# A change to a kernel

A Trainium2 kernel in raw Bass. Each change is traced through the code before it is run; then its result is given, and at the end why.

## The inputs

From the reference program:

~~~python
kernel_name = 'mk_xattn_seq_d1_seqx_r4_71cd49'
_drawn_inputs = setup_inputs
def setup_inputs(seed: int=0):
    np.random.seed(seed)
    _w = jnp.asarray
    def _rec_inputs():
        import jax
        import jax.numpy as jnp
        _rk = jax.random.key(seed)
        x = -0.000125 + 0.9999 * jax.random.normal(jax.random.fold_in(_rk, 1), (16, 112, 512), jnp.float32)
        _lenS = 112 - jax.random.randint(jax.random.fold_in(_rk, 7), (16,), 0, max(1, 112 // 4) + 1, jnp.int32)
        _lenS2 = 375 - jax.random.randint(jax.random.fold_in(_rk, 8), (16,), 0, max(1, 375 // 4) + 1, jnp.int32)
        _ctx_1024P = jax.random.normal(jax.random.fold_in(_rk, 11), (16, 16, 256), jnp.float32)
        _ctx_1024c = jax.random.dirichlet(jax.random.fold_in(_rk, 511), 0.3 * jnp.ones((16,), jnp.float32), (16, 375))
        _ctx_1024t = jnp.einsum('bsk,bkd->bsd', _ctx_1024c, _ctx_1024P)
        _ctx_1024t = _ctx_1024t * jax.lax.rsqrt(jnp.mean(jnp.square(_ctx_1024t)) + 1e-12) * 0.953939
        ctx_1024 = 4.13588e-05 + 0.999923 * (_ctx_1024t + 0.3 * jax.random.normal(jax.random.fold_in(_rk, 611), (16, 375, 256), jnp.float32))
        return (x, ctx_1024)
    x, ctx_1024 = _rec_inputs()
    def _L0_xattn_setup():
        import jax, jax.numpy as jnp
        import numpy as np
        EPS = 1e-06
        def _rmsnorm(x, w):
            var = jnp.mean(jnp.square(x), axis=-1, keepdims=True)
            return x * jax.lax.rsqrt(var + EPS) * w
        key = jax.random.key(seed)
        ks = jax.random.split(key, 6)
        B, N, M = (4, 1024, 512)
        d_model, memory_dim = (512, 256)
        hidden_states = jax.random.normal(ks[0], (B, N, d_model), dtype=jnp.float32)
        memory = jax.random.normal(ks[1], (B, M, memory_dim), dtype=jnp.float32)
        W_mem = jax.random.normal(ks[2], (d_model, memory_dim), dtype=jnp.float32) / np.sqrt(memory_dim)
        W_gate = jax.random.normal(ks[3], (d_model, 2 * d_model), dtype=jnp.float32) / np.sqrt(2 * d_model)
        b_gate = jax.random.normal(ks[4], (d_model,), dtype=jnp.float32) * 0.01
        norm_w = jnp.ones((d_model,), dtype=jnp.float32)
        return {'hidden_states': hidden_states, 'memory': memory, 'W_mem': W_mem, 'W_gate': W_gate, 'b_gate': b_gate, 'norm_w': norm_w}
    _L0_xattn_all = _L0_xattn_setup()
    _L0_xattn_in = {k: v for k, v in _L0_xattn_all.items() if k in ('W_mem', 'W_gate', 'b_gate', 'norm_w')}
    del _L0_xattn_all
    return {'x': x, 'ctx_1024': ctx_1024, 'L0_xattn_W_mem': _L0_xattn_in['W_mem'], 'L0_xattn_W_gate': _L0_xattn_in['W_gate'], 'L0_xattn_b_gate': _L0_xattn_in['b_gate'], 'L0_xattn_norm_w': _L0_xattn_in['norm_w']}
def setup_inputs(seed=0):
    import zlib
    import numpy as np
    out = dict(_drawn_inputs(seed))
    spreads = {'L0_xattn_norm_w': (1.0, 0.2)}
    factors = {'L0_xattn_b_gate': 50.776}
    for name, (base, spread) in spreads.items():
        noise = np.random.default_rng([zlib.crc32(name.encode()), seed]).standard_normal(out[name].shape)
        drawn = base * np.exp(spread * noise) if base else spread * noise
        out[name] = jnp.asarray(drawn.astype(out[name].dtype))
    for name, factor in factors.items():
        out[name] = (out[name] * factor).astype(out[name].dtype)
    return out
~~~

## The kernel

This version passes the check below.

~~~python
from contextlib import ExitStack
import concourse.bass as bass
from concourse import mybir
ALU = mybir.AluOpType
ACT = mybir.ActivationFunctionType
AX = mybir.AxisListType
F32 = mybir.dt.float32
F32R = mybir.dt.float32r
P = 128
B, N, M, D, E = 16, 112, 375, 512, 256
GROUP = 4
G = B // GROUP
NG = GROUP * N
KD, KE = D // P, E // P
MT = -(-M // P)
MROWS = [min(P, M - P * t) for t in range(MT)]
SCORE_SCALE = float(D) ** -0.5
EPS = 1e-6
WARM_UP = 8
DVE_OUT = KD - 1
HALVES = [slice(0, NG // 2), slice(NG // 2, NG)]
ALL = slice(0, NG)
def build(nc: bass.Bass, xT, memT, memN, w_mem, w_memT, w_gateT, vecs, outT):
    with ExitStack() as ctx:
        def sb(name, shape, dt=F32):
            return ctx.enter_context(nc.sbuf_tensor(name, shape, dt))
        def bank(name):
            return ctx.enter_context(nc.psum_tensor(name, [P, 512], F32))
        def sem(name):
            return ctx.enter_context(nc.semaphore(name))
        x = sb("x", [P, G, KD, NG])
        x_hi = sb("x_hi", [P, G, KD, NG], F32R)
        x_lo = sb("x_lo", [P, G, KD, NG], F32R)
        wq = sb("wq", [P, KD, E])
        wq_hi = sb("wq_hi", [P, KD, E], F32R)
        wq_lo = sb("wq_lo", [P, KD, E], F32R)
        wc = sb("wc", [P, KE, D])
        wc_hi = sb("wc_hi", [P, KE, D], F32R)
        wc_lo = sb("wc_lo", [P, KE, D], F32R)
        wg = sb("wg", [P, 2 * KD, D])
        wg_hi = sb("wg_hi", [P, KD, D], F32R)
        wg_lo = sb("wg_lo", [P, KD, D], F32R)
        ww_hi = sb("ww_hi", [P, KE, D], F32R)
        ww_lo = sb("ww_lo", [P, KE, D], F32R)
        bw = sb("bw", [P, 2 * KD])
        half_b = sb("half_b", [P, KD])
        ident = sb("ident", [N, N])
        mean_of = sb("mean_of", [P, P])
        mem_t = sb("mem_t", [P, GROUP, KE * M])
        mem_n = sb("mem_n", [P, GROUP, MT * E])
        qT = sb("qT", [P, KE, NG])
        neg_max = sb("neg_max", [P, GROUP])
        row_sum = sb("row_sum", [P, GROUP])
        row_inv = sb("row_inv", [P, GROUP])
        probs = sb("probs", [P, GROUP, M])
        probsT = sb("probsT", [P, 2, MT * N])
        aT_hi = sb("aT_hi", [P, 2, KE, NG], F32R)
        aT_lo = sb("aT_lo", [P, 2, KE, NG], F32R)
        spent = wg[:, KD:].rearrange("p k d -> p (k d)")
        gated = spent[:, 0:2 * NG].rearrange("p (s n) -> p s n", s=2)
        squares = spent[:, 2 * NG:4 * NG].rearrange("p (s n) -> p s n", s=2)
        sq_sum = sb("sq_sum", [P, NG])
        rstd = sb("rstd", [P, NG])
        eps = sb("eps", [P, 1])
        p_scores = bank("p_scores")
        p_probsT = bank("p_probsT")
        p_aT = bank("p_aT")
        p_q0 = bank("p_q0")
        p_logit = [bank("p_logit0"), bank("p_logit1")]
        p_ctx = [bank("p_ctx0"), bank("p_ctx1")]
        p_q = [p_q0, p_aT]
        p_scores_first = [p_scores, p_ctx[0], p_ctx[1], p_logit[1]]
        p_ww = [p_logit[0], p_q0]
        p_probsT_first = [p_probsT, p_scores, p_ctx[0], p_ctx[1]]
        ld_x = [sem(f"ld_x_{g}") for g in range(G)]
        ld_x0 = [sem(f"ld_x0_{k}") for k in range(KD)]
        ld_wq = [sem(f"ld_wq_{k}") for k in range(KD)]
        ld_wc, ld_wg1, ld_wg2, ld_bw = (sem(n) for n in ("ld_wc", "ld_wg1", "ld_wg2", "ld_bw"))
        ld_memT = [sem(f"ld_memT{j}") for j in range(GROUP)]
        ld_memN = [sem(f"ld_memN{j}") for j in range(GROUP)]
        stored = sem("stored")
        zeroed, consts, bias_halved = sem("zeroed"), sem("consts"), sem("bias_halved")
        x0_hi, x0_lo, x1_hi, xs_hi, x1_lo, xs_lo = (sem(n) for n in ("x0_hi", "x0_lo", "x1_hi", "xs_hi", "x1_lo", "xs_lo"))
        wq_hi_ok, wq_lo_ok = sem("wq_hi_ok"), sem("wq_lo_ok")
        wc_hi_ok, wc_lo_ok = sem("wc_hi_ok"), sem("wc_lo_ok")
        wg_hi_ok, wg_lo_ok = sem("wg_hi_ok"), sem("wg_lo_ok")
        ww_made, ww_hi_ok, ww_lo_ok = sem("ww_made"), sem("ww_hi_ok"), sem("ww_lo_ok")
        q_made, q_ready = sem("q_made"), sem("q_ready")
        scores_made, max_made, exp_made, inv_made, probs_ready = (
            sem(n) for n in ("scores_made", "max_made", "exp_made", "inv_made", "probs_ready"))
        probsT_made, probsT_ready = sem("probsT_made"), sem("probsT_ready")
        aT_made, aT_hi_ready, aT_lo_ready = sem("aT_made"), sem("aT_hi_ready"), sem("aT_lo_ready")
        logit_made, ctx_made, tanh_made, gated_made, fused_made, sq_made = (
            sem(n) for n in ("logit_made", "ctx_made", "tanh_made", "gated_made", "fused_made", "sq_made"))
        sq_added, weighted = sem("sq_added"), sem("weighted")
        sq_sum_made, mean_made, log_made, rstd_made, out_made, pool_out_made = (
            sem(n) for n in ("sq_sum_made", "mean_made", "log_made", "rstd_made", "out_made", "pool_out_made"))
        def f32(ap):
            return ap.bitcast(F32)
        block = ctx.enter_context(nc.Block())
        @block.sync
        def _(sp):
            def load_memT(b, j):
                sp.dma_start(mem_t[:, j, :], memT[b]).then_inc(ld_memT[j], 16)
            def load_memN(b, j):
                sp.dma_start(mem_n[:, j, :], memN[b]).then_inc(ld_memN[j], 16)
            for k in range(KD):
                sp.dma_start(wq[:, k], w_mem[:, k]).then_inc(ld_wq[k], 16)
                sp.dma_start(x[:, 0, k], xT[0, :, k]).then_inc(ld_x0[k], 16)
            load_memT(0, 0)
            sp.dma_start(wg[:, KD:], w_gateT[:, KD:]).then_inc(ld_wg2, 16)
            for j in range(1, GROUP):
                load_memT(j, j)
            sp.dma_start(wg[:, 0:KD], w_gateT[:, 0:KD]).then_inc(ld_wg1, 16)
            for j in range(GROUP):
                load_memN(j, j)
            sp.dma_start(wc[:, :, :], w_memT).then_inc(ld_wc, 16)
            sp.dma_start(bw[:, :], vecs).then_inc(ld_bw, 16)
            for g in range(1, G):
                sp.dma_start(x[:, g], xT[g]).then_inc(ld_x[g], 16)
            with sp.Fori(1, G) as g:
                for j in range(GROUP):
                    sp.wait_ge(aT_made, GROUP * g + (j - GROUP + 1))
                    load_memT(GROUP * g + j, j)
                    load_memN(GROUP * g + j, j)
            with sp.Fori(0, G - 1) as g:
                for c in range(KD):
                    if c < DVE_OUT:
                        sp.wait_ge(out_made, DVE_OUT * g + c + 1)
                    else:
                        sp.wait_ge(pool_out_made, (KD - DVE_OUT) * g + c - DVE_OUT + 1)
                    sp.dma_start(outT[g, :, c], x[:, g, c]).then_inc(stored, 16)
            for h, rows in enumerate(HALVES):
                for c in range(KD):
                    if c < DVE_OUT:
                        sp.wait_ge(out_made, DVE_OUT * (G - 1 + h) + c + 1)
                    else:
                        sp.wait_ge(pool_out_made, (KD - DVE_OUT) * (G - 1 + h) + c - DVE_OUT + 1)
                    sp.dma_start(outT[G - 1, :, c, rows], x[:, G - 1, c, rows]).then_inc(stored, 16)
            sp.wait_ge(stored, 16 * KD * (G + 1))
        @block.tensor
        def _(pe):
            def three(out, w_hi, w_lo, m_hi, m_lo, first, last):
                pe.matmul(out, w_hi, m_hi, start=first, stop=False)
                pe.matmul(out, w_lo, m_hi, start=False, stop=False)
                return pe.matmul(out, w_hi, m_lo, start=False, stop=last)
            def q_part(g, e, k):
                return three(p_q[e][:, 0:NG], wq_hi[:, k, e * P:(e + 1) * P], wq_lo[:, k, e * P:(e + 1) * P],
                             x_hi[:, g, k], x_lo[:, g, k], k == 0, k == KD - 1)
            def product_of_weights(e):
                for k in range(KD):
                    mm = pe.matmul(p_ww[e][:, 0:D], wq[:, k, e * P:(e + 1) * P], wg[:, KD + k],
                                   start=(k == 0), stop=(k == KD - 1))
                mm.then_inc(ww_made, 1)
            def score(b, j, into=p_scores):
                pe.wait_ge(ld_memT[j], 16 * (b // GROUP + 1) if isinstance(b, int) else b * 4 + (16 - 4 * j))
                for e in range(KE):
                    mm = pe.matmul(into[0:N, 0:M], qT[:, e, j * N:(j + 1) * N],
                                   mem_t[:, j, e * M:(e + 1) * M], start=(e == 0), stop=(e == KE - 1))
                mm.then_inc(scores_made, 1)
            def transpose_probs(b, j, into=p_probsT):
                pe.wait_ge(probs_ready, b + 1)
                for t in range(MT):
                    mm = pe.transpose(into[0:MROWS[t], t * N:(t + 1) * N],
                                      probs[0:N, j, t * P:t * P + MROWS[t]], ident[:, :])
                mm.then_inc(probsT_made, 1)
            def attend(b, j):
                pe.wait_ge(probsT_ready, b + 1)
                pe.wait_ge(ld_memN[j], 16 * (b // GROUP + 1) if isinstance(b, int) else b * 4 + (16 - 4 * j))
                for e in range(KE):
                    for t in range(MT):
                        mm = pe.matmul(p_aT[:, e * N:(e + 1) * N],
                                       mem_n[0:MROWS[t], j, t * E + e * P:t * E + (e + 1) * P],
                                       probsT[0:MROWS[t], j % 2, t * N:(t + 1) * N],
                                       start=(t == 0), stop=(t == MT - 1))
                mm.then_inc(aT_made, 1)
            def logits_from_x(g, c, ks=range(KD)):
                for k in ks:
                    mm = three(p_logit[c % 2][:, 0:NG], wg_hi[:, k, c * P:(c + 1) * P],
                               wg_lo[:, k, c * P:(c + 1) * P], x_hi[:, g, k], x_lo[:, g, k], k == 0, False)
                return mm
            def logits_from_a(g, c, par):
                for e in range(KE):
                    mm = three(p_logit[c % 2][:, 0:NG], ww_hi[:, e, c * P:(c + 1) * P],
                               ww_lo[:, e, c * P:(c + 1) * P], aT_hi[:, par, e], aT_lo[:, par, e],
                               False, e == KE - 1)
                mm.then_inc(logit_made, 1)
            def context(g, c, par, into=None, rows=ALL):
                into = into or p_ctx[c % 2]
                for e in range(KE):
                    mm = three(into[:, rows], wc_hi[:, e, c * P:(c + 1) * P], wc_lo[:, e, c * P:(c + 1) * P],
                               aT_hi[:, par, e, rows], aT_lo[:, par, e, rows], e == 0, e == KE - 1)
                mm.then_inc(ctx_made, 1)
            def mean_square(count, into=p_logit[1], rows=ALL):
                pe.wait_ge(sq_sum_made, count)
                pe.matmul(into[:, rows], mean_of[:, :], sq_sum[:, rows], start=True, stop=True).then_inc(mean_made, 1)
            pe.wait_ge(consts, 1)
            for _ in range(WARM_UP):
                pe.matmul(p_scores[:, 0:P], mean_of[:, :], mean_of[:, :], start=True, stop=True)
            for k in range(KD):
                pe.wait_ge(wq_lo_ok, k + 1)
                pe.wait_ge(x0_lo, k + 1)
                for e in range(KE):
                    mm = q_part(0, e, k)
                    if k == KD - 1:
                        mm.then_inc(q_made, 1)
            pe.wait_ge(ld_wg2, 16)
            product_of_weights(0)
            pe.wait_ge(q_ready, KE)
            for j in range(GROUP):
                score(j, j, p_scores_first[j])
            product_of_weights(1)
            pe.wait_ge(consts, 2)
            pe.wait_ge(ww_lo_ok, 1)
            for j in range(GROUP + 1):
                if j < GROUP:
                    transpose_probs(j, j, p_probsT_first[j])
                    pe.wait_ge(wg_lo_ok, j + 1)
                    logits_from_x(0, 0, [j])
                if j:
                    if j > 1:
                        pe.wait_ge(aT_lo_ready, j - 1)
                    attend(j - 1, j - 1)
            pe.wait_ge(wc_lo_ok, KE)
            pe.wait_ge(ww_lo_ok, KE)
            with pe.Fori(1, G) as g:
                par = (g + 1) % 2
                pe.wait_ge(xs_lo, g)
                for e in range(KE):
                    if e:
                        pe.wait_ge(aT_lo_ready, GROUP * g)
                    for k in range(KD):
                        mm = q_part(g, e, k)
                    mm.then_inc(q_made, 1)
                for j in range(GROUP):
                    b = GROUP * g + j
                    if j == 0:
                        logits_from_a(g - 1, 0, par)
                        pe.wait_ge(q_ready, KE * g + KE)
                        score(b, j)
                        context(g - 1, 0, par)
                        logits_from_x(g - 1, 1, range(0, KD // 2))
                        transpose_probs(b, j)
                        logits_from_x(g - 1, 1, range(KD // 2, KD))
                    elif j < GROUP - 1:
                        pe.wait_ge(exp_made, b)
                        score(b, j)
                        logits_from_a(g - 1, j, par)
                        if j >= 2:
                            pe.wait_ge(gated_made, KD * g + (j - 1 - KD))
                        context(g - 1, j, par)
                        transpose_probs(b, j)
                        pe.wait_ge(tanh_made, KD * g + (j - KD))
                        logits_from_x(g - 1, j + 1)
                    else:
                        logits_from_a(g - 1, j, par)
                        pe.wait_ge(gated_made, KD * g + (j - 1 - KD))
                        context(g - 1, j, par)
                        pe.wait_ge(exp_made, b)
                        score(b, j)
                        pe.wait_ge(tanh_made, KD * g + (j - KD))
                        logits_from_x(g, 0)
                        transpose_probs(b, j)
                        mean_square(g)
                    pe.wait_ge(aT_lo_ready, b)
                    attend(b, j)
            par = (G - 1) % 2
            first = KD * (G - 1)
            pe.wait_ge(log_made, G - 1)
            logits_from_x(G - 1, 1)
            pe.wait_ge(aT_lo_ready, B)
            for c in range(KD):
                logits_from_a(G - 1, c, par)
                if c >= 2:
                    pe.wait_ge(gated_made, first + c - 1)
                if c < KD - 1:
                    context(G - 1, c, par)
                if 1 <= c < KD - 1:
                    pe.wait_ge(tanh_made, first + c)
                    logits_from_x(G - 1, c + 1)
            for h, rows in enumerate(HALVES):
                if h == 1:
                    pe.wait_ge(gated_made, first + KD - 1)
                context(G - 1, KD - 1, par, p_ctx[(KD - 1 + h) % 2], rows)
            for h, rows in enumerate(HALVES):
                mean_square(G + h, [p_logit[0], p_scores][h], rows)
        @block.scalar
        def _(act):
            def exponentials(b, j, scores=p_scores):
                act.wait_ge(max_made, b + 1)
                nc.scalar.activation(probs[0:N, j], scores[0:N, 0:M], ACT.Exp, bias=neg_max[0:N, j:j + 1],
                                     accum_out=row_sum[0:N, j:j + 1]).then_inc(exp_made, 1)
            def read_q(g):
                for e in range(KE):
                    act.wait_ge(q_made, KE * g + e + 1)
                    nc.scalar.activation(qT[:, e], p_q[e][:, 0:NG], ACT.Copy, scale=SCORE_SCALE).then_inc(q_ready, 1)
            def high_a(b, j, par):
                act.wait_ge(aT_made, b + 1)
                nc.scalar.activation(aT_hi[:, par, :, j * N:(j + 1) * N],
                                     p_aT[:, 0:KE * N].rearrange("p (e n) -> p e n", e=KE),
                                     ACT.Copy).then_inc(aT_hi_ready, 1)
            def tanh(g, c):
                act.wait_ge(logit_made, KD * g + c + 1)
                nc.scalar.activation(gated[:, c % 2], p_logit[c % 2][:, 0:NG], ACT.Tanh, bias=half_b[:, c:c + 1],
                                     scale=0.5).then_inc(tanh_made, 1)
            def square(g, c, h=0, rows=ALL):
                act.wait_ge(fused_made, KD * g + c + h + 1)
                if c >= 2:
                    act.wait_ge(sq_added, (KD - 2) * g + 1)
                nc.scalar.activation(squares[:, c % 2, rows], x[:, g, c, rows], ACT.Square).then_inc(sq_made, 1)
            def weight(g, c, h=0, rows=ALL):
                nc.scalar.activation(x[:, g, c, rows], x[:, g, c, rows], ACT.Copy,
                                     scale=bw[:, KD + c:KD + c + 1]).then_inc(weighted, 1)
            def root(count, mean=p_logit[1], rows=ALL):
                act.wait_ge(mean_made, count)
                nc.scalar.activation(rstd[:, rows], mean[:, rows], ACT.Ln, bias=eps[:, 0:1]).then_inc(log_made, 1)
                act.wait_ge(log_made, count)
                nc.scalar.activation(rstd[:, rows], rstd[:, rows], ACT.Exp, scale=-0.5).then_inc(rstd_made, 1)
            for k in range(KD):
                act.wait_ge(ld_wq[k], 16)
                nc.scalar.activation(wq_hi[:, k], wq[:, k], ACT.Copy).then_inc(wq_hi_ok, 1)
                act.wait_ge(ld_x0[k], 16)
                nc.scalar.activation(x_hi[:, 0, k], x[:, 0, k], ACT.Copy).then_inc(x0_hi, 1)
            read_q(0)
            def high_ww(e):
                act.wait_ge(ww_made, e + 1)
                nc.scalar.activation(ww_hi[:, e], p_ww[e][:, 0:D], ACT.Copy).then_inc(ww_hi_ok, 1)
            high_ww(0)
            for j in range(GROUP):
                exponentials(j, j, p_scores_first[j])
            act.wait_ge(ld_wg1, 16)
            for k in range(KD):
                nc.scalar.activation(wg_hi[:, k], wg[:, k], ACT.Copy).then_inc(wg_hi_ok, 1)
            high_ww(1)
            for j in range(GROUP):
                high_a(j, j, 0)
                if j == 0:
                    act.wait_ge(ld_x[1], 16)
                nc.scalar.activation(x_hi[:, 1, j], x[:, 1, j], ACT.Copy).then_inc(x1_hi, 1)
                if j == 1:
                    act.wait_ge(ld_wc, 16)
                    for e in range(KE):
                        nc.scalar.activation(wc_hi[:, e], wc[:, e], ACT.Copy, scale=0.5).then_inc(wc_hi_ok, 1)
            for g in range(2, G):
                act.wait_ge(ld_x[g], 16)
                nc.scalar.activation(x_hi[:, g], x[:, g], ACT.Copy).then_inc(xs_hi, 1)
            act.wait_ge(bias_halved, 2)
            with act.Fori(1, G) as g:
                read_q(g)
                for j in range(GROUP):
                    b = GROUP * g + j
                    if 0 < j < GROUP - 1:
                        exponentials(b, j)
                        tanh(g - 1, j)
                    else:
                        tanh(g - 1, j)
                        exponentials(b, j)
                    if j < GROUP - 1:
                        high_a(b, j, g % 2)
                        square(g - 1, j)
                        weight(g - 1, j)
                    else:
                        nc.scalar.preload_act_table_set("natural_log_exp_and_others")
                        square(g - 1, j)
                        weight(g - 1, j)
                        root(g)
                        high_a(b, j, g % 2)
            for c in range(KD - 1):
                tanh(G - 1, c)
                square(G - 1, c)
                weight(G - 1, c)
            tanh(G - 1, KD - 1)
            nc.scalar.preload_act_table_set("natural_log_exp_and_others")
            for h, rows in enumerate(HALVES):
                square(G - 1, KD - 1, h, rows)
            for h, rows in enumerate(HALVES):
                weight(G - 1, KD - 1, h, rows)
            for h, rows in enumerate(HALVES):
                root(G + h, [p_logit[0], p_scores][h], rows)
        @block.vector
        def _(dve):
            def low(out, whole, high, ready, done):
                if ready is not None:
                    dve.wait_ge(*ready)
                nc.vector.tensor_tensor(out, whole, f32(high), ALU.subtract).then_inc(done, 1)
            def neg_row_max(b, j, scores=p_scores):
                dve.wait_ge(scores_made, b + 1)
                nc.vector.tensor_reduce(neg_max[0:N, j:j + 1], scores[0:N, 0:M], AX.X, ALU.max,
                                        negate=True).then_inc(max_made, 1)
            def normalise(b, j):
                dve.wait_ge(exp_made, b + 1)
                nc.vector.reciprocal(row_inv[0:N, j:j + 1], row_sum[0:N, j:j + 1]).then_inc(inv_made, 1)
                dve.wait_ge(inv_made, b + 1)
                nc.vector.tensor_scalar(probs[0:N, j], probs[0:N, j], row_inv[0:N, j:j + 1], None,
                                        ALU.mult).then_inc(probs_ready, 1)
            def read_probsT(b, j, bank=p_probsT):
                dve.wait_ge(probsT_made, b + 1)
                full = (MT - 1) * N
                nc.vector.tensor_copy(probsT[:, j % 2, 0:full], bank[:, 0:full])
                nc.vector.tensor_copy(probsT[0:MROWS[-1], j % 2, full:], bank[0:MROWS[-1], full:MT * N])\
                    .then_inc(probsT_ready, 1)
            def low_a(b, j, par):
                dve.wait_ge(aT_hi_ready, b + 1)
                low(aT_lo[:, par, :, j * N:(j + 1) * N], p_aT[:, 0:KE * N].rearrange("p (e n) -> p e n", e=KE),
                    aT_hi[:, par, :, j * N:(j + 1) * N], None, aT_lo_ready)
            def gate_context(g, c, h=0, rows=ALL):
                if not h:
                    dve.wait_ge(tanh_made, KD * g + c + 1)
                dve.wait_ge(ctx_made, KD * g + c + h + 1)
                nc.vector.scalar_tensor_tensor(out=gated[:, c % 2, rows], in0=gated[:, c % 2, rows], scalar=1.0,
                                               in1=p_ctx[(c + h) % 2][:, rows], op0=ALU.add, op1=ALU.mult)\
                    .then_inc(gated_made, 1)
                dve.wait_ge(gated_made, KD * g + c + h + 1)
                nc.vector.tensor_tensor(x[:, g, c, rows], x[:, g, c, rows], gated[:, c % 2, rows], ALU.add)\
                    .then_inc(fused_made, 1)
            def output(g, c, rows=ALL):
                nc.vector.tensor_tensor(x[:, g, c, rows], x[:, g, c, rows], rstd[:, rows], ALU.mult).then_inc(out_made, 1)
            for k in range(KD):
                low(wq_lo[:, k], wq[:, k], wq_hi[:, k], (wq_hi_ok, k + 1), wq_lo_ok)
                low(x_lo[:, 0, k], x[:, 0, k], x_hi[:, 0, k], (x0_hi, k + 1), x0_lo)
            def low_ww(e):
                low(ww_lo[:, e], p_ww[e][:, 0:D], ww_hi[:, e], (ww_hi_ok, e + 1), ww_lo_ok)
            low_ww(0)
            neg_row_max(0, 0, p_scores_first[0])
            for j in range(GROUP):
                if j < GROUP - 1:
                    neg_row_max(j + 1, j + 1, p_scores_first[j + 1])
                normalise(j, j)
            for k in range(KD):
                low(wg_lo[:, k], wg[:, k], wg_hi[:, k], (wg_hi_ok, k + 1), wg_lo_ok)
            for j in range(GROUP + 1):
                if j < GROUP:
                    read_probsT(j, j, p_probsT_first[j])
                if j:
                    low_a(j - 1, j - 1, 0)
                else:
                    low_ww(1)
            for e in range(KE):
                dve.wait_ge(wc_hi_ok, e + 1)
                nc.vector.scalar_tensor_tensor(out=wc_lo[:, e], in0=wc[:, e], scalar=0.5, in1=f32(wc_hi[:, e]),
                                               op0=ALU.mult, op1=ALU.subtract).then_inc(wc_lo_ok, 1)
            dve.wait_ge(ld_bw, 16)
            nc.vector.tensor_scalar(half_b[:, :], bw[:, 0:KD], 0.5, None, ALU.mult).then_inc(bias_halved, 1)
            nc.vector.memset(eps[:, :], EPS).then_inc(bias_halved, 1)
            with dve.Fori(1, G) as g:
                for j in range(GROUP):
                    b = GROUP * g + j
                    if j < GROUP - 1:
                        neg_row_max(b, j)
                        normalise(b, j)
                        gate_context(g - 1, j)
                    else:
                        gate_context(g - 1, j)
                        neg_row_max(b, j)
                        normalise(b, j)
                    read_probsT(b, j)
                    low_a(b, j, g % 2)
                dve.wait_ge(weighted, KD * g)
                dve.wait_ge(rstd_made, g)
                for c in range(DVE_OUT):
                    output(g - 1, c)
            for c in range(KD - 1):
                gate_context(G - 1, c)
            for h, rows in enumerate(HALVES):
                gate_context(G - 1, KD - 1, h, rows)
            for h, rows in enumerate(HALVES):
                dve.wait_ge(sq_added, (KD - 2) * G)
                dve.wait_ge(sq_made, KD * G + h)
                nc.vector.tensor_tensor(sq_sum[:, rows], sq_sum[:, rows], squares[:, (KD - 1) % 2, rows], ALU.add)\
                    .then_inc(sq_sum_made, 1)
            dve.wait_ge(weighted, KD * G + 1)
            for h, rows in enumerate(HALVES):
                dve.wait_ge(rstd_made, G + h)
                for c in range(DVE_OUT):
                    output(G - 1, c, rows)
        @block.gpsimd
        def _(pool):
            nc.gpsimd.memset(mean_of[:, :], 1.0 / D).then_inc(consts, 1)
            nc.gpsimd.memset(ident[:, :], 0.0).then_inc(zeroed, 1)
            pool.wait_ge(zeroed, 1)
            nc.gpsimd.affine_select(out=ident[:, :], in_=ident[:, :], compare_op=ALU.not_equal, fill=1.0, base=0,
                                    pattern=[[-1, N]], channel_multiplier=1).then_inc(consts, 1)
            for k in range(KD):
                pool.wait_ge(x1_hi, k + 1)
                nc.gpsimd.tensor_tensor(x_lo[:, 1, k], x[:, 1, k], f32(x_hi[:, 1, k]), ALU.subtract)\
                    .then_inc(xs_lo if k == KD - 1 else x1_lo, 1)
            for g in range(2, G):
                pool.wait_ge(xs_hi, g - 1)
                nc.gpsimd.tensor_tensor(x_lo[:, g], x[:, g], f32(x_hi[:, g]), ALU.subtract).then_inc(xs_lo, 1)
            def add_squares(g, c):
                pool.wait_ge(sq_made, KD * g + c + 1)
                if c == 1:
                    nc.gpsimd.tensor_tensor(sq_sum[:, :], squares[:, 0], squares[:, 1], ALU.add).then_inc(sq_added, 1)
                else:
                    pool.wait_ge(sq_added, (KD - 2) * g + c - 1)
                    nc.gpsimd.tensor_tensor(sq_sum[:, :], sq_sum[:, :], squares[:, c % 2], ALU.add)\
                        .then_inc(sq_added if c < KD - 1 else sq_sum_made, 1)
            with pool.Fori(0, G - 1) as g:
                for c in range(1, KD):
                    add_squares(g, c)
                pool.wait_ge(weighted, KD * g + KD)
                pool.wait_ge(rstd_made, g + 1)
                for c in range(DVE_OUT, KD):
                    nc.gpsimd.tensor_tensor(x[:, g, c], x[:, g, c], rstd[:, :], ALU.mult).then_inc(pool_out_made, 1)
            for c in range(1, KD - 1):
                add_squares(G - 1, c)
            pool.wait_ge(weighted, KD * G + 1)
            for h, rows in enumerate(HALVES):
                pool.wait_ge(rstd_made, G + h)
                for c in range(DVE_OUT, KD):
                    nc.gpsimd.tensor_tensor(x[:, G - 1, c, rows], x[:, G - 1, c, rows], rstd[:, rows], ALU.mult)\
                        .then_inc(pool_out_made, 1)
_INS = ["x", "ctx_1024", "L0_xattn_W_mem", "L0_xattn_W_gate", "L0_xattn_b_gate", "L0_xattn_norm_w"]
def kernel(**inputs):
    import numpy as np
    import concourse.bacc as bacc
    from concourse.bass_utils import run_bass_kernel_spmd as run
    x, mem, w_mem, w_gate, b_gate, norm_w = (np.asarray(inputs[n]) for n in _INS)
    def lay(a):
        return np.ascontiguousarray(a)
    padded = np.zeros((B, MT * P, E), mem.dtype)
    padded[:, :M] = mem
    arrays = {
        "xT": lay(x.reshape(G, NG, KD, P).transpose(0, 3, 2, 1)),
        "memT": lay(mem.reshape(B, M, KE, P).transpose(0, 3, 2, 1)).reshape(B, P, KE * M),
        "memN": lay(padded.reshape(B, MT, P, E).transpose(0, 2, 1, 3)).reshape(B, P, MT * E),
        "w_mem": lay(w_mem.reshape(KD, P, E).transpose(1, 0, 2)),
        "w_memT": lay(w_mem.reshape(D, KE, P).transpose(2, 1, 0)),
        "w_gateT": lay(w_gate.reshape(D, 2 * KD, P).transpose(2, 1, 0)),
        "vecs": lay(np.concatenate([b_gate.reshape(KD, P), norm_w.reshape(KD, P)]).transpose()),
    }
    nc = bacc.Bacc("TRN2", target_bir_lowering=False, num_devices=1)
    args = [nc.dram_tensor(n, a.shape, mybir.dt.from_np(a.dtype), kind="ExternalInput").ap() for n, a in arrays.items()]
    out = nc.dram_tensor("outT", (G, P, KD, NG), F32, kind="ExternalOutput").ap()
    build(nc, *args, out)
    r = run(nc, [arrays], core_ids=[0])
    return r.results[0]["outT"].transpose(0, 3, 2, 1).reshape(B, N, D)
~~~

## The check

Each version is built for the chip and then run in the instruction-level simulator with its race detector on. The run must end, and the outputs must be finite and agree with the reference within bounds. A version can fail by a data race, a semaphore race, a deadlock, NaN or inf, wrong values, a read of memory that it has not written, or a refusal by the build. The simulator fills memory that was never written with NaN and refuses most reads of bytes that still belong to an earlier tile.

## Change 1, to the kernel above

~~~diff
--- before.py
+++ after.py
@@ -12,6 +12,7 @@
 G = B // GROUP
 NG = GROUP * N
 KD, KE = D // P, E // P
+M2 = M + M % 2
 MT = -(-M // P)
 MROWS = [min(P, M - P * t) for t in range(MT)]
 SCORE_SCALE = float(D) ** -0.5
@@ -46,21 +47,24 @@
         half_b = sb("half_b", [P, KD])
         ident = sb("ident", [N, N])
         mean_of = sb("mean_of", [P, P])
-        mem_t = sb("mem_t", [P, GROUP, KE * M])
+        mem_t = sb("mem_t", [P, 2, KE * M2])
+        mem_t_hi = sb("mem_t_hi", [P, 2, KE * M2], F32R)
+        mem_t_lo = sb("mem_t_lo", [P, 2, KE * M2], F32R)
         mem_n = sb("mem_n", [P, GROUP, MT * E])
-        qT = sb("qT", [P, KE, NG])
+        q_hi = sb("q_hi", [P, KE, NG], F32R)
+        q_lo = sb("q_lo", [P, KE, NG], F32R)
         neg_max = sb("neg_max", [P, GROUP])
         row_sum = sb("row_sum", [P, GROUP])
         row_inv = sb("row_inv", [P, GROUP])
         probs = sb("probs", [P, GROUP, M])
-        probsT = sb("probsT", [P, 2, MT * N])
         aT_hi = sb("aT_hi", [P, 2, KE, NG], F32R)
         aT_lo = sb("aT_lo", [P, 2, KE, NG], F32R)
         spent = wg[:, KD:].rearrange("p k d -> p (k d)")
         gated = spent[:, 0:2 * NG].rearrange("p (s n) -> p s n", s=2)
         squares = spent[:, 2 * NG:4 * NG].rearrange("p (s n) -> p s n", s=2)
-        sq_sum = sb("sq_sum", [P, NG])
-        rstd = sb("rstd", [P, NG])
+        split = wg[:, 0:KD].rearrange("p k d -> p (k d)")
+        sq_sum, rstd = split[:, 0:NG], split[:, NG:2 * NG]
+        probsT = split[:, 2 * NG:2 * NG + 2 * MT * N].rearrange("p (s n) -> p s n", s=2)
         eps = sb("eps", [P, 1])
         p_scores = bank("p_scores")
         p_probsT = bank("p_probsT")
@@ -72,6 +76,7 @@
         p_scores_first = [p_scores, p_ctx[0], p_ctx[1], p_logit[1]]
         p_ww = [p_logit[0], p_q0]
         p_probsT_first = [p_probsT, p_scores, p_ctx[0], p_ctx[1]]
+        p_aT_first = [p_aT, p_logit[1]] * (GROUP // 2)
         ld_x = [sem(f"ld_x_{g}") for g in range(G)]
         ld_x0 = [sem(f"ld_x0_{k}") for k in range(KD)]
         ld_wq = [sem(f"ld_wq_{k}") for k in range(KD)]
@@ -85,7 +90,8 @@
         wc_hi_ok, wc_lo_ok = sem("wc_hi_ok"), sem("wc_lo_ok")
         wg_hi_ok, wg_lo_ok = sem("wg_hi_ok"), sem("wg_lo_ok")
         ww_made, ww_hi_ok, ww_lo_ok = sem("ww_made"), sem("ww_hi_ok"), sem("ww_lo_ok")
-        q_made, q_ready = sem("q_made"), sem("q_ready")
+        q_made, q_hi_ready, q_ready = sem("q_made"), sem("q_hi_ready"), sem("q_ready")
+        memT_hi_ready, memT_ready = sem("memT_hi_ready"), sem("memT_ready")
         scores_made, max_made, exp_made, inv_made, probs_ready = (
             sem(n) for n in ("scores_made", "max_made", "exp_made", "inv_made", "probs_ready"))
         probsT_made, probsT_ready = sem("probsT_made"), sem("probsT_ready")
@@ -101,15 +107,18 @@
         @block.sync
         def _(sp):
             def load_memT(b, j):
-                sp.dma_start(mem_t[:, j, :], memT[b]).then_inc(ld_memT[j], 16)
+                if not (isinstance(b, int) and b < 2):
+                    sp.wait_ge(memT_ready, b - 1)
+                sp.dma_start(mem_t[:, j % 2, :], memT[b]).then_inc(ld_memT[j], 16)
             def load_memN(b, j):
                 sp.dma_start(mem_n[:, j, :], memN[b]).then_inc(ld_memN[j], 16)
             for k in range(KD):
                 sp.dma_start(wq[:, k], w_mem[:, k]).then_inc(ld_wq[k], 16)
                 sp.dma_start(x[:, 0, k], xT[0, :, k]).then_inc(ld_x0[k], 16)
-            load_memT(0, 0)
+            for j in range(2):
+                load_memT(j, j)
             sp.dma_start(wg[:, KD:], w_gateT[:, KD:]).then_inc(ld_wg2, 16)
-            for j in range(1, GROUP):
+            for j in range(2, GROUP):
                 load_memT(j, j)
             sp.dma_start(wg[:, 0:KD], w_gateT[:, 0:KD]).then_inc(ld_wg1, 16)
             for j in range(GROUP):
@@ -121,8 +130,8 @@
             with sp.Fori(1, G) as g:
                 for j in range(GROUP):
                     sp.wait_ge(aT_made, GROUP * g + (j - GROUP + 1))
+                    load_memN(GROUP * g + j, j)
                     load_memT(GROUP * g + j, j)
-                    load_memN(GROUP * g + j, j)
             with sp.Fori(0, G - 1) as g:
                 for c in range(KD):
                     if c < DVE_OUT:
@@ -131,13 +140,11 @@
                         sp.wait_ge(pool_out_made, (KD - DVE_OUT) * g + c - DVE_OUT + 1)
                     sp.dma_start(outT[g, :, c], x[:, g, c]).then_inc(stored, 16)
             for h, rows in enumerate(HALVES):
-                for c in range(KD):
-                    if c < DVE_OUT:
-                        sp.wait_ge(out_made, DVE_OUT * (G - 1 + h) + c + 1)
-                    else:
-                        sp.wait_ge(pool_out_made, (KD - DVE_OUT) * (G - 1 + h) + c - DVE_OUT + 1)
-                    sp.dma_start(outT[G - 1, :, c, rows], x[:, G - 1, c, rows]).then_inc(stored, 16)
-            sp.wait_ge(stored, 16 * KD * (G + 1))
+                sp.wait_ge(out_made, DVE_OUT * (G + h))
+                sp.dma_start(outT[G - 1, :, 0:DVE_OUT, rows], x[:, G - 1, 0:DVE_OUT, rows]).then_inc(stored, 16)
+                sp.wait_ge(pool_out_made, (KD - DVE_OUT) * (G + h))
+                sp.dma_start(outT[G - 1, :, DVE_OUT:, rows], x[:, G - 1, DVE_OUT:, rows]).then_inc(stored, 16)
+            sp.wait_ge(stored, 16 * (KD * (G - 1) + 2 * len(HALVES)))
         @block.tensor
         def _(pe):
             def three(out, w_hi, w_lo, m_hi, m_lo, first, last):
@@ -153,10 +160,11 @@
                                    start=(k == 0), stop=(k == KD - 1))
                 mm.then_inc(ww_made, 1)
             def score(b, j, into=p_scores):
-                pe.wait_ge(ld_memT[j], 16 * (b // GROUP + 1) if isinstance(b, int) else b * 4 + (16 - 4 * j))
-                for e in range(KE):
-                    mm = pe.matmul(into[0:N, 0:M], qT[:, e, j * N:(j + 1) * N],
-                                   mem_t[:, j, e * M:(e + 1) * M], start=(e == 0), stop=(e == KE - 1))
+                pe.wait_ge(memT_ready, b + 1)
+                for e in range(KE):
+                    cols = slice(e * M2, (e + 1) * M2)
+                    mm = three(into[0:N, 0:M2], q_hi[:, e, j * N:(j + 1) * N], q_lo[:, e, j * N:(j + 1) * N],
+                               mem_t_hi[:, j % 2, cols], mem_t_lo[:, j % 2, cols], e == 0, e == KE - 1)
                 mm.then_inc(scores_made, 1)
             def transpose_probs(b, j, into=p_probsT):
                 pe.wait_ge(probs_ready, b + 1)
@@ -164,12 +172,12 @@
                     mm = pe.transpose(into[0:MROWS[t], t * N:(t + 1) * N],
                                       probs[0:N, j, t * P:t * P + MROWS[t]], ident[:, :])
                 mm.then_inc(probsT_made, 1)
-            def attend(b, j):
+            def attend(b, j, into=p_aT):
                 pe.wait_ge(probsT_ready, b + 1)
                 pe.wait_ge(ld_memN[j], 16 * (b // GROUP + 1) if isinstance(b, int) else b * 4 + (16 - 4 * j))
                 for e in range(KE):
                     for t in range(MT):
-                        mm = pe.matmul(p_aT[:, e * N:(e + 1) * N],
+                        mm = pe.matmul(into[:, e * N:(e + 1) * N],
                                        mem_n[0:MROWS[t], j, t * E + e * P:t * E + (e + 1) * P],
                                        probsT[0:MROWS[t], j % 2, t * N:(t + 1) * N],
                                        start=(t == 0), stop=(t == MT - 1))
@@ -209,7 +217,8 @@
             pe.wait_ge(q_ready, KE)
             for j in range(GROUP):
                 score(j, j, p_scores_first[j])
-            product_of_weights(1)
+                if j == 1:
+                    product_of_weights(1)
             pe.wait_ge(consts, 2)
             pe.wait_ge(ww_lo_ok, 1)
             for j in range(GROUP + 1):
@@ -218,9 +227,9 @@
                     pe.wait_ge(wg_lo_ok, j + 1)
                     logits_from_x(0, 0, [j])
                 if j:
-                    if j > 1:
-                        pe.wait_ge(aT_lo_ready, j - 1)
-                    attend(j - 1, j - 1)
+                    if j > 2:
+                        pe.wait_ge(aT_lo_ready, j - 2)
+                    attend(j - 1, j - 1, p_aT_first[j - 1])
             pe.wait_ge(wc_lo_ok, KE)
             pe.wait_ge(ww_lo_ok, KE)
             with pe.Fori(1, G) as g:
@@ -293,11 +302,19 @@
             def read_q(g):
                 for e in range(KE):
                     act.wait_ge(q_made, KE * g + e + 1)
-                    nc.scalar.activation(qT[:, e], p_q[e][:, 0:NG], ACT.Copy, scale=SCORE_SCALE).then_inc(q_ready, 1)
-            def high_a(b, j, par):
+                    nc.scalar.activation(q_hi[:, e], p_q[e][:, 0:NG], ACT.Copy, scale=SCORE_SCALE).then_inc(q_hi_ready, 1)
+            def high_memory(b, j):
+                if isinstance(b, int):
+                    if b >= 2:
+                        act.wait_ge(scores_made, b - 1)
+                    act.wait_ge(ld_memT[j], 16)
+                else:
+                    act.wait_ge(ld_memT[j], GROUP * b + (16 - GROUP * j))
+                nc.scalar.activation(mem_t_hi[:, j % 2], mem_t[:, j % 2], ACT.Copy).then_inc(memT_hi_ready, 1)
+            def high_a(b, j, par, bank=p_aT):
                 act.wait_ge(aT_made, b + 1)
                 nc.scalar.activation(aT_hi[:, par, :, j * N:(j + 1) * N],
-                                     p_aT[:, 0:KE * N].rearrange("p (e n) -> p e n", e=KE),
+                                     bank[:, 0:KE * N].rearrange("p (e n) -> p e n", e=KE),
                                      ACT.Copy).then_inc(aT_hi_ready, 1)
             def tanh(g, c):
                 act.wait_ge(logit_made, KD * g + c + 1)
@@ -321,23 +338,30 @@
                 nc.scalar.activation(wq_hi[:, k], wq[:, k], ACT.Copy).then_inc(wq_hi_ok, 1)
                 act.wait_ge(ld_x0[k], 16)
                 nc.scalar.activation(x_hi[:, 0, k], x[:, 0, k], ACT.Copy).then_inc(x0_hi, 1)
+            high_memory(0, 0)
+            high_memory(1, 1)
             read_q(0)
             def high_ww(e):
                 act.wait_ge(ww_made, e + 1)
                 nc.scalar.activation(ww_hi[:, e], p_ww[e][:, 0:D], ACT.Copy).then_inc(ww_hi_ok, 1)
             high_ww(0)
             for j in range(GROUP):
+                if j == 1:
+                    high_memory(2, 2)
+                    high_memory(3, 3)
                 exponentials(j, j, p_scores_first[j])
-            act.wait_ge(ld_wg1, 16)
-            for k in range(KD):
-                nc.scalar.activation(wg_hi[:, k], wg[:, k], ACT.Copy).then_inc(wg_hi_ok, 1)
-            high_ww(1)
+                if j == 1:
+                    act.wait_ge(ld_wg1, 16)
+                    for k in range(KD):
+                        nc.scalar.activation(wg_hi[:, k], wg[:, k], ACT.Copy).then_inc(wg_hi_ok, 1)
+                    high_ww(1)
             for j in range(GROUP):
-                high_a(j, j, 0)
+                high_a(j, j, 0, p_aT_first[j])
                 if j == 0:
                     act.wait_ge(ld_x[1], 16)
-                nc.scalar.activation(x_hi[:, 1, j], x[:, 1, j], ACT.Copy).then_inc(x1_hi, 1)
-                if j == 1:
+                for k in range(2 * j, min(2 * j + 2, KD)):
+                    nc.scalar.activation(x_hi[:, 1, k], x[:, 1, k], ACT.Copy).then_inc(x1_hi, 1)
+                if j == 2:
                     act.wait_ge(ld_wc, 16)
                     for e in range(KE):
                         nc.scalar.activation(wc_hi[:, e], wc[:, e], ACT.Copy, scale=0.5).then_inc(wc_hi_ok, 1)
@@ -346,23 +370,26 @@
                 nc.scalar.activation(x_hi[:, g], x[:, g], ACT.Copy).then_inc(xs_hi, 1)
             act.wait_ge(bias_halved, 2)
             with act.Fori(1, G) as g:
+                high_memory(GROUP * g, 0)
                 read_q(g)
                 for j in range(GROUP):
                     b = GROUP * g + j
-                    if 0 < j < GROUP - 1:
+                    if j == 0:
+                        tanh(g - 1, j)
+                    if j < GROUP - 1:
+                        high_memory(b + 1, j + 1)
                         exponentials(b, j)
-                        tanh(g - 1, j)
-                    else:
-                        tanh(g - 1, j)
-                        exponentials(b, j)
-                    if j < GROUP - 1:
+                        if j:
+                            tanh(g - 1, j)
                         high_a(b, j, g % 2)
                         square(g - 1, j)
                         weight(g - 1, j)
                     else:
+                        tanh(g - 1, j)
+                        square(g - 1, j)
+                        exponentials(b, j)
+                        weight(g - 1, j)
                         nc.scalar.preload_act_table_set("natural_log_exp_and_others")
-                        square(g - 1, j)
-                        weight(g - 1, j)
                         root(g)
                         high_a(b, j, g % 2)
             for c in range(KD - 1):
@@ -399,9 +426,17 @@
                 nc.vector.tensor_copy(probsT[:, j % 2, 0:full], bank[:, 0:full])
                 nc.vector.tensor_copy(probsT[0:MROWS[-1], j % 2, full:], bank[0:MROWS[-1], full:MT * N])\
                     .then_inc(probsT_ready, 1)
-            def low_a(b, j, par):
+            def low_q(g):
+                for e in range(KE):
+                    dve.wait_ge(q_hi_ready, KE * g + e + 1)
+                    nc.vector.scalar_tensor_tensor(out=q_lo[:, e], in0=p_q[e][:, 0:NG], scalar=SCORE_SCALE,
+                                                   in1=f32(q_hi[:, e]), op0=ALU.mult, op1=ALU.subtract)\
+                        .then_inc(q_ready, 1)
+            def low_memory(b, j):
+                low(mem_t_lo[:, j % 2], mem_t[:, j % 2], mem_t_hi[:, j % 2], (memT_hi_ready, b + 1), memT_ready)
+            def low_a(b, j, par, bank=p_aT):
                 dve.wait_ge(aT_hi_ready, b + 1)
-                low(aT_lo[:, par, :, j * N:(j + 1) * N], p_aT[:, 0:KE * N].rearrange("p (e n) -> p e n", e=KE),
+                low(aT_lo[:, par, :, j * N:(j + 1) * N], bank[:, 0:KE * N].rearrange("p (e n) -> p e n", e=KE),
                     aT_hi[:, par, :, j * N:(j + 1) * N], None, aT_lo_ready)
             def gate_context(g, c, h=0, rows=ALL):
                 if not h:
@@ -418,23 +453,32 @@
             for k in range(KD):
                 low(wq_lo[:, k], wq[:, k], wq_hi[:, k], (wq_hi_ok, k + 1), wq_lo_ok)
                 low(x_lo[:, 0, k], x[:, 0, k], x_hi[:, 0, k], (x0_hi, k + 1), x0_lo)
+            low_memory(0, 0)
+            low_memory(1, 1)
+            low_q(0)
             def low_ww(e):
                 low(ww_lo[:, e], p_ww[e][:, 0:D], ww_hi[:, e], (ww_hi_ok, e + 1), ww_lo_ok)
             low_ww(0)
             neg_row_max(0, 0, p_scores_first[0])
-            for j in range(GROUP):
-                if j < GROUP - 1:
-                    neg_row_max(j + 1, j + 1, p_scores_first[j + 1])
-                normalise(j, j)
+            neg_row_max(1, 1, p_scores_first[1])
+            normalise(0, 0)
+            low_memory(2, 2)
+            low_memory(3, 3)
+            normalise(1, 1)
             for k in range(KD):
                 low(wg_lo[:, k], wg[:, k], wg_hi[:, k], (wg_hi_ok, k + 1), wg_lo_ok)
-            for j in range(GROUP + 1):
+            neg_row_max(2, 2, p_scores_first[2])
+            low_ww(1)
+            neg_row_max(3, 3, p_scores_first[3])
+            dve.wait_ge(wg_lo_ok, KD)
+            read_probsT(0, 0, p_probsT_first[0])
+            normalise(2, 2)
+            for j in range(1, GROUP + 1):
                 if j < GROUP:
                     read_probsT(j, j, p_probsT_first[j])
-                if j:
-                    low_a(j - 1, j - 1, 0)
-                else:
-                    low_ww(1)
+                if j == 1:
+                    normalise(3, 3)
+                low_a(j - 1, j - 1, 0, p_aT_first[j - 1])
             for e in range(KE):
                 dve.wait_ge(wc_hi_ok, e + 1)
                 nc.vector.scalar_tensor_tensor(out=wc_lo[:, e], in0=wc[:, e], scalar=0.5, in1=f32(wc_hi[:, e]),
@@ -443,10 +487,13 @@
             nc.vector.tensor_scalar(half_b[:, :], bw[:, 0:KD], 0.5, None, ALU.mult).then_inc(bias_halved, 1)
             nc.vector.memset(eps[:, :], EPS).then_inc(bias_halved, 1)
             with dve.Fori(1, G) as g:
+                low_memory(GROUP * g, 0)
+                low_q(g)
                 for j in range(GROUP):
                     b = GROUP * g + j
                     if j < GROUP - 1:
                         neg_row_max(b, j)
+                        low_memory(b + 1, j + 1)
                         normalise(b, j)
                         gate_context(g - 1, j)
                     else:
@@ -522,7 +569,7 @@
     padded[:, :M] = mem
     arrays = {
         "xT": lay(x.reshape(G, NG, KD, P).transpose(0, 3, 2, 1)),
-        "memT": lay(mem.reshape(B, M, KE, P).transpose(0, 3, 2, 1)).reshape(B, P, KE * M),
+        "memT": lay(padded[:, :M2].reshape(B, M2, KE, P).transpose(0, 3, 2, 1)).reshape(B, P, KE * M2),
         "memN": lay(padded.reshape(B, MT, P, E).transpose(0, 2, 1, 3)).reshape(B, P, MT * E),
         "w_mem": lay(w_mem.reshape(KD, P, E).transpose(1, 0, 2)),
         "w_memT": lay(w_mem.reshape(D, KE, P).transpose(2, 1, 0)),
~~~

### Trace

1. The diff, in order.
- M2 = 376.
- mem_t shrinks to two slots, and mem_t_hi/lo and q_hi/q_lo are new. sq_sum, rstd and probsT move into wg[:, 0:KD].
- p_aT_first = [p_aT, p_logit1, p_aT, p_logit1]. New semaphores are q_hi_ready, memT_hi_ready and memT_ready.
- sync: load_memT waits on memT_ready, loads are reordered, and the last stores are merged.
- tensor: score takes three products, attend gets `into`, product_of_weights(1) moves after score(1), and the prologue wait changes to `j > 2`, count j - 2.
- scalar: high_memory is added, exponentials(2) and (3) come after the wg and ww work, x_hi[1] is split over two trips, and the loop is reordered.
- vector: low_q and low_memory are added and the prologue is reordered.
- host: memT is padded to 376 columns.

2. Space, in bytes per partition.
- x and its halves 86016; wq 12288; wc 12288; wg 16384; wg_hi/lo 16384; ww 8192.
- mem_t three times 6016 = 18048; mem_n 12288; q 7168; probs 6000; aT 14336.
- ident, mean_of and the small ones 1060.
- Total 210452. The Trainium skill's SBUF page gives 224 - 16 = about 208 KiB. It fits, with small padding to spare.

3. Can the views in wg[:, 0:KD] collide? The width is 2048 words. sq_sum takes 0-447, rstd 448-895, and probsT 896 + 672 = 1568. The readers of wg[:, 0:KD] are wg_hi (ACT) and wg_lo (DVE). read_probsT(0) follows `dve.wait_ge(wg_lo_ok, KD)`, and each wg_lo waited for its wg_hi. Pool's sq_sum needs sq_made, reached much later. Closed.

4. mem_t slots. load_memT(2) waits memT_ready >= 1, which is low_memory(0), itself behind high_memory(0). load 3 waits 2. In the loop b = 4 waits 3 and b = 15 waits 14, each time the drain of b - 2. ld_memT in the loop: 4b + 16 - 4j at b = 9, j = 1 is 48 = 16*3, the third load into j = 1. Correct.

5. mem_t_hi/lo slots against PE readers. high_memory(2) waits scores_made >= 1 and high_memory(3) waits 2. In the loop, high_memory(b+1) follows exponentials(b-1), which needed max_made b and so score(b-1). low_memory(b+1) follows neg_row_max(b). The old hi is also read by low_memory two batches back, and the load's memT_ready wait covers that. Closed. Padding column 376 is loaded as zeros, and score writes 376 columns of a 512-column bank while the readers take 375.

6. q. read_q and low_q read p_q[e], and q_ready is raised by DVE after ACT's hi. PE's score waits for KE of them before product_of_weights(1) reuses p_q0 and before attend reuses p_aT. q_hi/q_lo for g are rewritten after exponentials(4g-1) on ACT and neg_row_max(4g-1) on DVE, so score(4g-1) is over.

7. Does the prologue deadlock?
- ACT: memory 0, 1; q; ww 0; exp 0; memory 2, 3; exp 1; wg; ww 1; exp 2; exp 3.
- DVE: memory 0, 1; q; ww 0; max 0, 1; norm 0; memory 2, 3; norm 1; wg_lo; max 2; ww 1; max 3; probsT 0; norm 2; probsT 1; norm 3.
- PE: score 0, 1; ww 1; score 2, 3; transposes.
Each wait has its producer earlier, on another queue or its own: high_ww(1) needs ww_made 2, which comes before score(2). No cycle.

8. Loop progress. At g = 1, j = 0, PE gives q, then logits; ACT does tanh, high_memory(5), exp(4). sync's load of 5 needs aT_made 2 and memT_ready 4, both met. At j = 3, ACT squares before exponentials; gate_context precedes neg_row_max on DVE, and PE runs context before score. It proceeds. At g = 3, load 15 needs aT_made 12 and memT_ready 14, supplied by earlier batches.

9. Prologue banks. The score banks are p_scores, p_ctx0, p_ctx1, p_logit1 for batches 0 to 3. The transpose banks for 1, 2 and 3 reuse the score banks 0, 1 and 2, and transpose(j) waits probs_ready j + 1, so exp(j) is done. Closed. The new use is attend(1) into p_logit1, which held score(3). Its readers are neg_row_max(3) on DVE and exponentials(3) on ACT.

10. Is exponentials(3) ordered before attend(1)? PE at trip j = 2 executes:
- `pe.wait_ge(probs_ready, b + 1)` with b = 2, value 3: norm 2, hence exp_made 3, which is exp(2);
- wg_lo_ok 3;
- no aT_lo_ready wait, because `if j > 2:` is false;
- in attend(1), `pe.wait_ge(probsT_ready, b + 1)`, value 2, and ld_memN[1] 16.
probsT_ready 2 comes from read_probsT(1). In the DVE loop at j = 1 that call stands before `if j == 1: normalise(3, 3)`, the first DVE action that waits exp_made 4. The DVE order does cover neg_row_max(3), but exp(3) has raised nothing that DVE has waited for by then.

11. Can another chain cover it? high_a(0) follows exp(3) on ACT, and its aT_hi_ready reaches DVE only in low_a(0), after read_probsT(1). PE's first aT_lo_ready wait is at j = 3. Earlier PE waits (consts, ww_lo_ok 1, q_ready) all precede exp(3). ld_memN in the prologue carries nothing from ACT later than high_memory(1), by way of the memT_ready waits on sync. max_made 4 merely permits exp(3) to start. So ACT's read of p_logit1 columns 0-374 and PE's write of columns 0-223 on all partitions are unordered. The Trainium skill's PSUM page calls for semaphore guarding by bank and quadrant, and engines are independent processors.

12. The other reuses of this bank. attend(3) at j = 4 waits aT_lo_ready 2, so attend(1)'s data is drained. attend(2) at j = 3 waits 1 for p_aT. The loop's logits_from_x(0, 1) into p_logit1 comes after aT_lo_ready 4 at e = 1. Only attend(1) lacks an edge. probsT slot 0 is rewritten by read_probsT(2) after low_a(0), so attend(0) is complete.

13. Remaining places. x_hi[1] is covered by k = 0, 1 at j = 0 and 2, 3 at j = 1. The stores total 16*(12 + 4) = 256, matching the final wait; their waits 12, 15 for out_made and 4, 5 for the pool are reached. aT_hi/lo through `bank` match attend's bank for each j.

14. Forecast. Typical timing would probably finish exp(3) before attend(1), so values may be right, yet no semaphore path orders the two accesses, and a race detector working from ordering should report it. No deadlock, space or value fault is met earlier. The expected failure is a race between exponentials(3) and attend(1) on p_logit1.

Verdict before the run: it fails with a data race (chance of passing: 8 in 100).

### Result

The version failed with a data race.

~~~text
PsumBankConflict: PSUM bank conflict (core 0): PE WRITE(p_logit1) and the earlier Activation READ(p_logit1) both use PSUM bank 5, partitions 0-31, and nothing orders them: the earlier instruction is Activation instruction #24 and engine PE is only synchronized with Activation instructions through #23.
Prior Instruction I-862 : ACT Activation wait:S[max_made]>=4 out=[dt.float32@probs_set+1125:[[1500, 112], [1, 375]], dt.float32@row_sum_set+3:[[4, 112], [1, 1]]] in=[dt.float32@p_logit1_set:[[512, 112], [1, 375]], dt.float32@neg_max_set+3:[[4, 112], [1, 1]], 1, 0] func=ActivationFunctionType.Exp  update:S[exp_made]++1
Current Instruction I-337 :  PE Matmult wait:S[ld_memN1]>=16 out=[dt.float32@p_logit1_set:[[512, 128], [1, 112]]] in=[dt.float32@wg_set+1232:[[4096, 128], [1, 112]], dt.float32@mem_n_set+768:[[3072, 128], [1, 128]]] start_tensor_calc=True stop_tensor_calc=False tile_size=(128, 128) tile_position=(0, 0) 
~~~

## Trying a fix

Steps 10 and 11 found this: Activation instruction #24 is exponentials(3) (update exp_made, max_made>=4), I-337 is attend(1) (ld_memN1>=16), both on p_logit1, and PE is synchronized through #23 only. PE needs exp_made 4 before attend(1), which leaves the DVE order alone.

~~~diff
--- before.py
+++ after.py
@@ -228,4 +228,6 @@
                     logits_from_x(0, 0, [j])
                 if j:
+                    if j == 2:
+                        pe.wait_ge(exp_made, GROUP)
                     if j > 2:
                         pe.wait_ge(aT_lo_ready, j - 2)
~~~

The fourth exp_made increment comes from exponentials(3), whose max_made wait also covers neg_row_max(3), so both readers precede attend(1). ACT reaches it on work PE has already issued: all four scores and product_of_weights(1). No cycle appears, and later exp_made increments follow the counted ones on ACT. Other bank reuses keep their edges; a fault hidden behind this first one is the remaining risk. Chance of passing: 88 in 100.

The patched version passed the check.

The pass confirms in the simulator that the wait for `exp_made` 4 orders the pair and brings no deadlock; the patched version was not run on a chip. It cures the fault. It gives up any overlap of attend(1) with exponentials(3), and keeps the second bank and the rest of the change. Moving `normalise(3, 3)` ahead of `read_probsT(1)` on DVE would carry the same order through `probsT_ready`; no run tested that.

## Why change 1 failed

The deciding rule is that two engines which touch one PSUM bank and quadrant need an order between them. The Trainium skill's PSUM page agrees: a simultaneous access raises `PSUM_COLLISION`, and the read mostly returns wrong data. A chip run is exposed whenever the two overlap (not run). Before the change, attend wrote only `p_aT`, and the first logits into `p_logit1` came behind `aT_lo_ready` 4, hence after exp(3).

The trace in hindsight. Steps 10 and 11 decided it, and they hold. The space total recounts to 210452 bytes and the final store count to 256. The pass of the patched version supports, in the simulator, the closures on space, deadlock, probsT placement and the other bank reuses. Step 14's remark that exp(3) would typically finish first rests on a guess about timing and stays open.

To carry over. When a change moves a matmul output into a bank that earlier held other results, list every engine that accesses the old contents and find, from the last such access on each, a path of waits and program order to the new write; a wait on an earlier batch's chain covers a later batch that used the bank only where that path passes through or behind the later batch's access.
